# Third-product blocks moved into the second sweep: plan, accumulator opening, partial sums and output order

A Trainium2 kernel in raw Bass, reviewed for correctness before it was run.

## The reference

~~~python
import numpy as np
import jax
import jax.numpy as jnp
def _softmax(x, axis=-1):
    return jax.nn.softmax(x, axis=axis)
def _gelu(x):
    return jax.nn.gelu(x, approximate=True)
def _silu(x):
    return jax.nn.silu(x)
def _sigmoid(x):
    return jax.nn.sigmoid(x)
def _layernorm(x, axis=-1, eps=1e-05):
    m = jnp.mean(x, axis=axis, keepdims=True)
    v = jnp.var(x, axis=axis, keepdims=True)
    return (x - m) / jnp.sqrt(v + eps)
def _scatter_add(tgt, idx, src, axis=0):
    return tgt.at[idx].add(src)
def _segment_sum(src, seg, n):
    return jax.ops.segment_sum(src, seg, n)
kernel_name = 'mk_adj_preln_d2_adj_r2_33d497'
def setup_inputs(seed: int=0):
    np.random.seed(seed)
    _w = jnp.asarray
    def _rec_inputs():
        import jax
        import jax.numpy as jnp
        _gk = jax.random.key(seed)
        x = -0.0005207 + 1.001 * jax.random.normal(jax.random.fold_in(_gk, 1), (8192, 128), jnp.float32)
        _a = jax.random.bernoulli(jax.random.fold_in(_gk, 2), 0.000244141, (8192, 8192))
        _a = jnp.logical_or(_a, jnp.swapaxes(_a, -1, -2))
        _a = jnp.logical_or(_a, jnp.eye(8192, dtype=bool))
        _af = _a.astype(jnp.float32)
        _af = _af * jax.random.uniform(jax.random.fold_in(_gk, 3), (8192, 8192), jnp.float32, 0.05, 1)
        adj = _af
        return (x, adj)
    x, adj = _rec_inputs()
    def _L0_gnn_setup():
        import jax, jax.numpy as jnp
        import numpy as np
        N = 8192
        F_IN = 128
        F_OUT = 128
        key = jax.random.key(seed)
        k1, k2, k3, k4 = jax.random.split(key, 4)
        x = jax.random.normal(k1, (N, F_IN), dtype=jnp.float32)
        adj = jax.random.uniform(k2, (N, N), dtype=jnp.float32)
        bound = 1.0 / np.sqrt(2 * F_IN)
        W = jax.random.uniform(k3, (F_OUT, 2 * F_IN), minval=-bound, maxval=bound, dtype=jnp.float32)
        b = jax.random.uniform(k4, (F_OUT,), minval=-bound, maxval=bound, dtype=jnp.float32)
        return {'x': x, 'adj': adj, 'W': W, 'b': b}
    _L0_gnn_all = _L0_gnn_setup()
    _L0_gnn_in = {k: v for k, v in _L0_gnn_all.items() if k in ('W', 'b')}
    del _L0_gnn_all
    def _L1_gnn_setup():
        import jax, jax.numpy as jnp
        import numpy as np
        N = 4096
        D = 128
        key = jax.random.key(seed)
        kx, ka, kw1, kw2 = jax.random.split(key, 4)
        x = jax.random.normal(kx, (N, D), dtype=jnp.float32)
        A = jax.random.uniform(ka, (N, N), dtype=jnp.float32)
        s = 0.05
        W1 = jax.random.normal(kw1, (D, D), dtype=jnp.float32) * s
        b1 = jnp.zeros((D,), dtype=jnp.float32)
        W2 = jax.random.normal(kw2, (D, D), dtype=jnp.float32) * s
        b2 = jnp.zeros((D,), dtype=jnp.float32)
        return {'x': x, 'A': A, 'W1': W1, 'b1': b1, 'W2': W2, 'b2': b2}
    _L1_gnn_all = _L1_gnn_setup()
    _L1_gnn_in = {k: v for k, v in _L1_gnn_all.items() if k in ('W1', 'b1', 'W2', 'b2')}
    del _L1_gnn_all
    return {'x': x, 'adj': adj, 'L0_gnn_W': _L0_gnn_in['W'], 'L0_gnn_b': _L0_gnn_in['b'], 'L1_gnn_W1': _L1_gnn_in['W1'], 'L1_gnn_b1': _L1_gnn_in['b1'], 'L1_gnn_W2': _L1_gnn_in['W2'], 'L1_gnn_b2': _L1_gnn_in['b2']}
def reference(x, adj, L0_gnn_W, L0_gnn_b, L1_gnn_W1, L1_gnn_b1, L1_gnn_W2, L1_gnn_b2):
    import jax
    import jax.numpy as jnp
    def _L0_gnn_ref(x, adj, W, b):
        import jax, jax.numpy as jnp
        import numpy as np
        N = 8192
        F_IN = 128
        F_OUT = 128
        neigh = adj @ x
        W_self = W[:, :F_IN]
        W_neigh = W[:, F_IN:]
        return x @ W_self.T + neigh @ W_neigh.T + b
    def _L1_gnn_ref(x, A, W1, b1, W2, b2):
        import jax, jax.numpy as jnp
        import numpy as np
        N = 4096
        D = 128
        h = jax.nn.relu(jnp.matmul(A, jnp.matmul(x, W1)) + b1)
        h = jax.nn.relu(jnp.matmul(A, jnp.matmul(h, W2)) + b2)
        return h
    h = jnp.maximum(_layernorm(x, axis=-1), 0.0)
    x = x + _L0_gnn_ref(h, adj, L0_gnn_W, L0_gnn_b)
    h = jnp.maximum(_layernorm(x, axis=-1), 0.0)
    x = x + _L1_gnn_ref(h, adj, L1_gnn_W1, L1_gnn_b1, L1_gnn_W2, L1_gnn_b2)
    return x
_drawn_inputs = setup_inputs
def setup_inputs(seed=0):
    import zlib
    import numpy as np
    out = dict(_drawn_inputs(seed))
    spreads = {'L1_gnn_b1': (0.0, 0.1), 'L1_gnn_b2': (0.0, 0.1)}
    factors = {}
    for name, (base, spread) in spreads.items():
        noise = np.random.default_rng([zlib.crc32(name.encode()), seed]).standard_normal(out[name].shape)
        drawn = base * np.exp(spread * noise) if base else spread * noise
        out[name] = jnp.asarray(drawn.astype(out[name].dtype))
    for name, factor in factors.items():
        out[name] = (out[name] * factor).astype(out[name].dtype)
    return out
~~~

## The kernel before

This version passed the check below.

~~~python
from contextlib import ExitStack
import concourse.bass as bass
from concourse import mybir
F32 = mybir.dt.float32
F32R = mybir.dt.float32r
BF16 = mybir.dt.bfloat16
ALU = mybir.AluOpType
ACT = mybir.ActivationFunctionType
P = 128
N = 8192
F = 128
R = 1024
CHUNKS = N // R
BANK = 512
HALVES = R // BANK
SLABS = R // P
PER_TILE = 2
TILES = SLABS // PER_TILE
DEPTH = 4
HALF = SLABS // 2
EPS = 1e-5
def plan():
    chunks = []
    for i in range(CHUNKS):
        lead, side = (i, 1, False), (0, 1, True)
        if i <= 1:
            runs = [(CHUNKS - i, [lead]), (i, [side])]
        else:
            pairs = min(CHUNKS - i, i)
            runs = [(pairs, [lead, side]), (CHUNKS - i - pairs, [(i + pairs, 1, False)]),
                    (i - pairs, [(pairs, 1, True)])]
        chunks.append((0, i, runs))
    for i in reversed(range(CHUNKS)):
        chunks.append((1, i, [(1, [(i, 1, False)]), (CHUNKS - 1 - i, [(CHUNKS - 1, -1, True)])]))
    for i in reversed(range(CHUNKS)):
        chunks.append((2, i, [(i + 1, [(i, -1, False)])]))
    return [(sweep, i, [run for run in runs if run[0]]) for sweep, i, runs in chunks]
def has_side(runs):
    return any(shared for _, blocks in runs for _, _, shared in blocks)
LEAD = (0, 1, 0)
SIDE = (1, 0, None)
def g_count(sweep, j, of_side):
    which = sweep + (1 if of_side else 0)
    if which == 0:
        return 1 + j
    if which == 1:
        return CHUNKS + 1 + j
    return 3 * CHUNKS - j
def build(nc, adj_t, x_rows, x_t, w0_t, b0, w1, b1, w2, b2, out_t):
    chunks = plan()
    starts = [0]
    for _, _, runs in chunks:
        starts.append(starts[-1] + sum(count * len(blocks) for count, blocks in runs))
    with ExitStack() as ctx:
        def sb(name, shape, dt=F32):
            return ctx.enter_context(nc.sbuf_tensor(name, shape, dt))
        def psum(name, shape):
            return ctx.enter_context(nc.psum_tensor(name, shape, F32))
        def sem(name):
            return ctx.enter_context(nc.semaphore(name))
        x1_dram = nc.dram_tensor("x1_t", [CHUNKS, F, R], F32, kind="Internal").ap()
        lead_acc = psum("lead_acc", [P, 2, R])
        side_acc = psum("side_acc", [P, R])
        work_ps = psum("work_ps", [P, R])
        g_all = sb("g_all", [P, 2, N])
        part = sb("part", [P, N])
        a_ring = sb("a_ring", [P, TILES, PER_TILE, R])
        a_high = sb("a_high", [P, DEPTH, R], F32R)
        a_rest = sb("a_rest", [P, DEPTH, R], F32R)
        g_high = sb("g_high", [P, 2, SLABS, F], F32R)
        g_rest = sb("g_rest", [P, 2, SLABS, F], F32R)
        x_buf = sb("x_buf", [P, 2, R])
        total = sb("total", [P, R])
        squares = sb("squares", [P, R])
        h_buf = sb("h_buf", [P, R])
        h_bufs = (h_buf, squares)
        x_norm = part
        base = g_all[:, 1]
        stats = sb("stats", [P, SLABS, 6])
        mean_var = sb("mean_var", [P, 2, SLABS, 2])
        dev = sb("dev", [P, 2, SLABS])
        inv = sb("inv", [P, SLABS])
        shift = sb("shift", [P, SLABS])
        w0_sb = sb("w0_sb", [P, 2, F])
        w1_sb = sb("w1_sb", [P, F])
        w2_sb = sb("w2_sb", [P, F])
        biases = sb("biases", [P, 3])
        eps_col = sb("eps_col", [P, 1])
        mean_col = sb("mean_col", [P, 1])
        centring = sb("centring", [P, F])
        table_ready = sb("table_ready", [P, 1])
        identity = sb("identity", [P, P])
        zeros = sb("zeros", [P, P], BF16)
        consts_loaded = sem("consts_loaded")
        consts_set = sem("consts_set")
        diagonals = sem("diagonals")
        tile_loaded = [sem(f"tile_loaded{v}") for v in range(TILES)]
        high_ready = sem("high_ready")
        g_high_ready = sem("g_high_ready")
        rest_ready = sem("rest_ready")
        slab_used = sem("slab_used")
        rows_loaded = [sem(f"rows_loaded{i}") for i in range(CHUNKS)]
        x_t_loaded = [sem(f"x_t_loaded{i}") for i in range(CHUNKS)]
        x1_stored = [sem(f"x1_stored{p}") for p in range(2)]
        x1_back = [sem(f"x1_back{p}") for p in range(2)]
        stats_ready = sem("stats_ready")
        var_ready = sem("var_ready")
        dev_ready = sem("dev_ready")
        inv_ready = sem("inv_ready")
        shift_ready = sem("shift_ready")
        rows_normed = sem("rows_normed")
        turned = sem("turned")
        h0_ready = sem("h0_ready")
        centred = sem("centred")
        squares_ready = sem("squares_ready")
        x1_var_ready = sem("x1_var_ready")
        g_product = sem("g_product")
        g_saved = sem("g_saved")
        self_product = sem("self_product")
        base_saved = sem("base_saved")
        sum_ready = sem("sum_ready")
        side_saved = sem("side_saved")
        h_ready = sem("h_ready")
        out_ready = sem("out_ready")
        out_stored = sem("out_stored")
        block = ctx.enter_context(nc.Block())
        def cols(half):
            return slice(half * BANK, (half + 1) * BANK)
        turned_ps, g0_ps, self_ps = work_ps[:], side_acc, lead_acc[:, 1]
        def spread_prologue(steps):
            return {b * SLABS + k: [(step, b + ahead) for step, ahead in todo if b + ahead < CHUNKS]
                    for b in range(CHUNKS) for k, todo in steps.items()}
        def chunk_cols(i):
            return slice(i * R, (i + 1) * R)
        def side_chunks(c):
            return sum(1 for _, _, runs in chunks[:c] if has_side(runs))
        def run_chunk(eng, c, one_block, hooks=None, at_side=None):
            sweep, _, runs = chunks[c]
            hooks = hooks or {}
            n_peeled = max(1 + max(hooks, default=-1) // SLABS, c == 0)
            n, done, side_open = starts[c], 0, False
            for count, blocks in runs:
                t = 0
                while t < count and (done < n_peeled or count - t == 1):
                    for j0, dj, shared in blocks:
                        if shared and at_side and not side_open:
                            at_side()
                            side_open = True
                        one_block(j0 + dj * t, n, shared, g_count(sweep, j0, shared) + t,
                                  {k - done * SLABS: f for k, f in hooks.items()
                                   if done * SLABS <= k < (done + 1) * SLABS})
                        n, done = n + 1, done + 1
                    t += 1
                if t == count:
                    continue
                if at_side and not side_open and any(shared for _, _, shared in blocks):
                    at_side()
                    side_open = True
                with eng.Fori(0, count - t) as k:
                    for q, (j0, dj, shared) in enumerate(blocks):
                        j = k + (j0 + t) if dj > 0 else k * -1 + (j0 - t)
                        one_block(j, k * len(blocks) + (n + q), shared, k + (g_count(sweep, j0, shared) + t), {})
                n += (count - t) * len(blocks)
        @block.sync
        def _(sp):
            def load_block(i, j, n):
                for v in range(TILES):
                    if not (isinstance(n, int) and n == 0):
                        sp.wait_ge(rest_ready, n * SLABS + (PER_TILE * (v + 1) - SLABS))
                    sp.dma_start(a_ring[:, v], adj_t[i, bass.ds(j * TILES + v, 1)].rearrange(
                        "o p s r -> p (o s) r")).then_inc(tile_loaded[v], 16)
            for i in range(3):
                sp.dma_start(x_norm[:, chunk_cols(i)], x_rows[i]).then_inc(rows_loaded[i], 16)
            sp.dma_start(w0_sb[:], w0_t.rearrange("(s p) f -> p s f", p=P)).then_inc(consts_loaded, 16)
            sp.dma_start(w1_sb[:], w1).then_inc(consts_loaded, 16)
            sp.dma_start(w2_sb[:], w2).then_inc(consts_loaded, 16)
            for q, b in enumerate((b0, b1, b2)):
                sp.dma_start(biases[:, q:q + 1], b).then_inc(consts_loaded, 16)
            sp.dma_start(base[:, chunk_cols(0)], x_t[0]).then_inc(x_t_loaded[0], 16)
            for c in range(len(chunks)):
                i = chunks[c][1]
                run_chunk(sp, c, lambda j, n, shared, g_needed, hook: load_block(i, j, n))
        @block.gpsimd
        def _(pool):
            nc.gpsimd.memset(identity[:], 0.0).then_inc(diagonals, 1)
            nc.gpsimd.memset(centring[:], -1.0 / F).then_inc(diagonals, 1)
            pool.wait_ge(diagonals, 2)
            for square, on_diagonal in ((identity, 1.0), (centring, 1.0 - 1.0 / F)):
                nc.gpsimd.affine_select(out=square[:], in_=square[:], compare_op=ALU.not_equal, fill=on_diagonal,
                                        base=0, pattern=[[-1, P]], channel_multiplier=1)
            nc.gpsimd.memset(mean_col[:], 1.0 / F)
            nc.gpsimd.memset(eps_col[:], EPS)
            nc.gpsimd.memset(zeros[:], 0.0).then_inc(consts_set, 1)
            for i in range(1, CHUNKS):
                if i >= 3:
                    pool.dma_start(x_norm[:, chunk_cols(i)], x_rows[i]).then_inc(rows_loaded[i], 16)
                pool.dma_start(base[:, chunk_cols(i)], x_t[i]).then_inc(x_t_loaded[i], 16)
            for i in range(CHUNKS):
                pool.wait_ge(sum_ready, i + 1)
                pool.dma_start(x1_dram[i], x_buf[:, i % 2]).then_inc(x1_stored[i % 2], 16)
            for p in range(2):
                pool.wait_ge(x1_stored[p], 16 * (CHUNKS // 2))
            for e, i in enumerate(reversed(range(CHUNKS))):
                if e < 2:
                    pool.wait_ge(centred, CHUNKS)
                else:
                    pool.wait_ge(out_ready, e - 1)
                pool.dma_start(x_buf[:, i % 2], x1_dram[i]).then_inc(x1_back[i % 2], 16)
                if e >= 1:
                    pool.wait_ge(out_ready, e)
                    pool.dma_start(out_t[i + 1], h_buf[:]).then_inc(out_stored, 16)
            pool.wait_ge(out_ready, CHUNKS)
            pool.dma_start(out_t[0], h_buf[:]).then_inc(out_stored, 16)
            pool.wait_ge(out_stored, 16 * CHUNKS)
        @block.scalar
        def _(act):
            def deviation(k, variances):
                nc.scalar.activation(dev[:, k % 2], variances, ACT.Sqrt, bias=eps_col[:, 0:1]).then_inc(dev_ready, 1)
            def row_deviation(i):
                act.wait_ge(var_ready, i + 1)
                deviation(i, mean_var[:, i % 2, :, 1])
            def norm_rows(i, slabs):
                act.wait_ge(shift_ready, i + 1)
                for s in slabs:
                    rows = x_norm[:, i * R + s * F:i * R + (s + 1) * F]
                    a = nc.scalar.activation(rows, rows, ACT.Relu, bias=shift[:, s:s + 1], scale=inv[:, s:s + 1])
                if s == SLABS - 1:
                    a.then_inc(rows_normed, 1)
            def norm_first_rows(i):
                norm_rows(i, range(HALF))
            def norm_last_rows(i):
                norm_rows(i, range(HALF, SLABS))
            def save_h0(i):
                act.wait_ge(turned, i + 1)
                if i >= 2:
                    act.wait_ge(self_product, i - 1)
                nc.scalar.activation(h_bufs[i % 2][:], turned_ps, ACT.Copy).then_inc(h0_ready, 1)
            def save_g0(i):
                act.wait_ge(g_product, i + 1)
                nc.scalar.activation(g_all[:, 0, chunk_cols(i)], g0_ps[:], ACT.Copy).then_inc(g_saved, 1)
            def relu_and_squares(c):
                act.wait_ge(centred, c + 1)
                nc.scalar.activation(h_buf[:], work_ps[:], ACT.Relu)
                nc.scalar.activation(squares[:], work_ps[:], ACT.Square).then_inc(squares_ready, 1)
            def x1_deviation(c):
                act.wait_ge(x1_var_ready, c + 1)
                deviation(CHUNKS + c, work_ps[:, 0:SLABS])
            def split_block(sweep, j, n, shared, g_needed, hook):
                for u in range(SLABS):
                    if u % PER_TILE == 0:
                        act.wait_ge(tile_loaded[u // PER_TILE], n * 16 + 16)
                    if not (isinstance(n, int) and n == 0) or u >= DEPTH:
                        act.wait_ge(slab_used, n * SLABS + (u + 1 - DEPTH))
                    nc.scalar.activation(a_high[:, u % DEPTH], a_ring[:, u // PER_TILE, u % PER_TILE],
                                         ACT.Copy).then_inc(high_ready, 1)
                    if u % HALF == 0:
                        a, b = (0, 2) if shared else (LEAD[sweep], LEAD[sweep] + 1)
                        if u == 0:
                            act.wait_ge(g_saved, g_needed)
                        nc.scalar.activation(
                            g_high[:, a:b, u:u + HALF].rearrange("p g s f -> p g (s f)"),
                            g_all[:, a:b, bass.ds(j * R + u * F, HALF * F)], ACT.Copy).then_inc(g_high_ready, 1)
                    for step, chunk in hook.get(u, ()):
                        step(chunk)
            def save_side(c):
                sweep, i, runs = chunks[c]
                if has_side(runs):
                    act.wait_ge(slab_used, SLABS * starts[c + 1])
                    if sweep == 1:
                        act.wait_ge(sum_ready, c + 1)
                    nc.scalar.activation(part[:, chunk_cols(i)], side_acc[:], ACT.Copy).then_inc(side_saved, 1)
            def relu(c):
                act.wait_ge(sum_ready, c + 1)
                e = c - 2 * CHUNKS
                if e >= 1:
                    act.wait_ge(out_stored, 16 * e)
                q = chunks[c][0]
                nc.scalar.activation(h_buf[:], total[:], ACT.Relu, bias=biases[:, q:q + 1]).then_inc(h_ready, 1)
            act.wait_ge(consts_set, 1)
            nc.scalar.activation(table_ready[:], eps_col[:], ACT.Sqrt)
            row_deviation(0)
            norm_first_rows(0)
            norm_last_rows(0)
            row_deviation(1)
            norm_first_rows(1)
            norm_last_rows(1)
            save_h0(0)
            row_deviation(2)
            save_g0(0)
            save_h0(1)
            norm_first_rows(2)
            norm_last_rows(2)
            for c in range(len(chunks)):
                sweep = chunks[c][0]
                hooks = {}
                if c == 0:
                    hooks = spread_prologue({2: [(row_deviation, 3)], 3: [(save_g0, 1)],
                                             5: [(norm_first_rows, 3), (save_h0, 2)], 7: [(norm_last_rows, 3)]})
                if c == 1:
                    act.wait_ge(consts_loaded, 16 * 6)
                if 1 <= c < CHUNKS:
                    hooks = {5: [(save_side, c - 1)], 7: [(relu_and_squares, c - 1)], 12: [(x1_deviation, c - 1)]}
                elif c > CHUNKS:
                    hooks = {4: [(relu, c - 1)], 5: [(save_side, c - 1)]}
                if c == CHUNKS:
                    save_side(c - 1)
                    relu_and_squares(c - 1)
                    x1_deviation(c - 1)
                run_chunk(act, c, lambda j, n, shared, g_needed, hook: split_block(
                    sweep, j, n, shared, g_needed, hook), hooks)
            relu(len(chunks) - 1)
        @block.vector
        def _(dve):
            def row_stats(i):
                dve.wait_ge(rows_loaded[i], 16)
                if i:
                    dve.wait_ge(var_ready, i)
                for s in range(SLABS):
                    bn = nc.vector.bn_stats(stats[:, s], x_norm[:, i * R + s * F:i * R + (s + 1) * F])
                bn.then_inc(stats_ready, 1)
                dve.wait_ge(stats_ready, i + 1)
                if i >= 2:
                    dve.wait_ge(dev_ready, i - 1)
                for s in range(SLABS):
                    bn = nc.vector.bn_aggr(mean_var[:, i % 2, s], stats[:, s])
                bn.then_inc(var_ready, 1)
            def invert(k):
                dve.wait_ge(dev_ready, k + 1)
                nc.vector.reciprocal(inv[:], dev[:, k % 2]).then_inc(inv_ready, 1)
                dve.wait_ge(inv_ready, k + 1)
            def row_shift(i):
                if i:
                    dve.wait_ge(rows_normed, i)
                invert(i)
                nc.vector.scalar_tensor_tensor(out=shift[:], in0=mean_var[:, i % 2, :, 0], scalar=-1.0, in1=inv[:],
                                               op0=ALU.mult, op1=ALU.mult).then_inc(shift_ready, 1)
            def add_base(i):
                dve.wait_ge(x_t_loaded[i], 16)
                dve.wait_ge(self_product, i + 1)
                nc.vector.scalar_tensor_tensor(out=base[:, chunk_cols(i)], in0=self_ps,
                                               scalar=biases[:, 0:1], in1=base[:, chunk_cols(i)],
                                               op0=ALU.add, op1=ALU.add).then_inc(base_saved, 1)
            def save_g1(c):
                invert(CHUNKS + c)
                dve.wait_ge(g_product, CHUNKS + c + 1)
                nc.vector.tensor_tensor(
                    g_all[:, 1, chunk_cols(c)].rearrange("p (s f) -> p s f", f=F),
                    work_ps[:].rearrange("p (s f) -> p s f", f=F),
                    inv[:].unsqueeze(2).to_broadcast([P, SLABS, F]), ALU.mult).then_inc(g_saved, 1)
            def save_g2(c):
                dve.wait_ge(g_product, CHUNKS + c + 1)
                nc.vector.tensor_copy(g_all[:, 0, chunk_cols(chunks[c][1])], work_ps[:]).then_inc(g_saved, 1)
            def split_block(sweep, j, n, shared, hook):
                for u in range(SLABS):
                    dve.wait_ge(high_ready, n * SLABS + (u + 1))
                    rest = nc.vector.tensor_tensor(a_rest[:, u % DEPTH], a_ring[:, u // PER_TILE, u % PER_TILE],
                                                   a_high[:, u % DEPTH].bitcast(F32), ALU.subtract)
                    if u % HALF == 0:
                        dve.wait_ge(g_high_ready, n * 2 + (u // HALF + 1))
                        a, b = (0, 2) if shared else (LEAD[sweep], LEAD[sweep] + 1)
                        rest = nc.vector.tensor_tensor(
                            g_rest[:, a:b, u:u + HALF].rearrange("p g s f -> p g (s f)"),
                            g_all[:, a:b, bass.ds(j * R + u * F, HALF * F)],
                            g_high[:, a:b, u:u + HALF].rearrange("p g s f -> p g (s f)").bitcast(F32),
                            ALU.subtract)
                    rest.then_inc(rest_ready, 1)
                    for step, chunk in hook.get(u, ()):
                        step(chunk)
            def finish_sum(c):
                sweep, i, _ = chunks[c]
                dve.wait_ge(slab_used, SLABS * starts[c + 1])
                acc = lead_acc[:, c % 2]
                if sweep == 0:
                    dve.wait_ge(base_saved, CHUNKS)
                    if i >= 2:
                        dve.wait_ge(x1_stored[i % 2], 16 * (i // 2))
                    nc.vector.tensor_tensor(x_buf[:, i % 2], acc, base[:, chunk_cols(i)], ALU.add
                                            ).then_inc(sum_ready, 1)
                elif (sweep == 1 and i == 0) or (sweep == 2 and i == CHUNKS - 1):
                    nc.vector.tensor_copy(total[:], acc).then_inc(sum_ready, 1)
                else:
                    dve.wait_ge(side_saved, side_chunks(CHUNKS) if sweep == 1 else side_chunks(2 * CHUNKS))
                    nc.vector.tensor_tensor(total[:], acc, part[:, chunk_cols(i)], ALU.add).then_inc(sum_ready, 1)
            def result(c):
                e = c - 2 * CHUNKS
                i = chunks[c][1]
                dve.wait_ge(h_ready, CHUNKS + e + 1)
                dve.wait_ge(x1_back[i % 2], 16 * (e // 2 + 1))
                nc.vector.tensor_tensor(h_buf[:], h_buf[:], x_buf[:, i % 2], ALU.add).then_inc(out_ready, 1)
            for i in range(3):
                row_stats(i)
                row_shift(i)
            dve.wait_ge(consts_loaded, 16 * 6)
            add_base(0)
            for c in range(len(chunks)):
                sweep = chunks[c][0]
                hooks = {}
                if c == 0:
                    hooks = spread_prologue({0: [(row_stats, 3)], 4: [(row_shift, 3)], 5: [(add_base, 1)]})
                if 1 <= c < CHUNKS:
                    hooks = {3: [(finish_sum, c - 1)], 15: [(save_g1, c - 1)]}
                elif CHUNKS < c <= 2 * CHUNKS:
                    hooks = {3: [(finish_sum, c - 1)], 7: [(save_g2, c - 1)]}
                elif c > 2 * CHUNKS:
                    hooks = {3: [(finish_sum, c - 1)], 6: [(result, c - 1)]}
                if c == CHUNKS:
                    finish_sum(c - 1)
                    save_g1(c - 1)
                run_chunk(dve, c, lambda j, n, shared, g_needed, hook: split_block(sweep, j, n, shared, hook), hooks)
            finish_sum(len(chunks) - 1)
            result(len(chunks) - 1)
        @block.tensor
        def _(pe):
            def turn(i):
                pe.wait_ge(rows_normed, i + 1)
                if i:
                    pe.wait_ge(h0_ready, i)
                for s in range(SLABS):
                    mm = nc.tensor.transpose(turned_ps[:, s * P:(s + 1) * P],
                                             x_norm[:, i * R + s * F:i * R + (s + 1) * F], identity[:])
                mm.then_inc(turned, 1)
            def g0(i):
                pe.wait_ge(h0_ready, i + 1)
                if i:
                    pe.wait_ge(g_saved, i)
                make_g(g0_ps, h_bufs[i % 2], w0_sb[:, 1])
            def self_term(i):
                if i:
                    pe.wait_ge(base_saved, i)
                for half in range(HALVES):
                    mm = nc.tensor.matmul(self_ps[:, cols(half)], w0_sb[:, 0], h_bufs[i % 2][:, cols(half)],
                                          start=True, stop=True)
                mm.then_inc(self_product, 1)
            def centre(c):
                pe.wait_ge(sum_ready, c + 1)
                pe.wait_ge(g_saved, CHUNKS + c)
                for half in range(HALVES):
                    mm = nc.tensor.matmul(work_ps[:, cols(half)], centring[:], x_buf[:, c % 2, cols(half)],
                                          start=True, stop=True)
                mm.then_inc(centred, 1)
            def x1_variance(c):
                pe.wait_ge(squares_ready, c + 1)
                for s in range(SLABS):
                    mm = nc.tensor.matmul(work_ps[:, s:s + 1], squares[:, s * P:(s + 1) * P], mean_col[:],
                                          start=True, stop=True)
                mm.then_inc(x1_var_ready, 1)
            def make_g(out, h, weights):
                for s in range(SLABS):
                    mm = nc.tensor.matmul(out[:, s * F:(s + 1) * F], h[:, s * P:(s + 1) * P], weights,
                                          start=True, stop=True)
                mm.then_inc(g_product, 1)
            def open_acc(acc):
                for half in range(HALVES):
                    nc.tensor.matmul(acc[:, half * BANK:half * BANK + 2], zeros[:], zeros[:, 0:2],
                                     start=True, stop=False, skip_group_check=True)
            def product_block(c, n, shared, hook):
                sweep = chunks[c][0]
                accs = [(LEAD[sweep], lead_acc[:, c % 2])]
                if shared:
                    accs.append((SIDE[sweep], side_acc[:]))
                for u in range(SLABS):
                    pe.wait_ge(rest_ready, n * SLABS + (u + 1))
                    for g, acc in accs:
                        for w, a in ((g_high, a_high), (g_high, a_rest), (g_rest, a_high)):
                            for half in range(HALVES):
                                mm = nc.tensor.matmul(acc[:, cols(half)], w[:, g, u], a[:, u % DEPTH, cols(half)],
                                                      start=False, stop=False, skip_group_check=True)
                    mm.then_inc(slab_used, 1)
                    for step, chunk in hook.get(u, ()):
                        step(chunk)
            pe.wait_ge(consts_set, 1)
            turn(0)
            pe.wait_ge(consts_loaded, 16 * 6)
            g0(0)
            self_term(0)
            turn(1)
            g0(1)
            def g1(c):
                pe.wait_ge(dev_ready, CHUNKS + c + 1)
                make_g(work_ps, h_buf, w1_sb[:])
            def g2(c):
                pe.wait_ge(h_ready, c - CHUNKS + 1)
                pe.wait_ge(g_saved, CHUNKS + c)
                make_g(work_ps, h_buf, w2_sb[:])
            def open_side(c):
                if side_chunks(c):
                    pe.wait_ge(side_saved, side_chunks(c))
                open_acc(side_acc[:])
            for c in range(len(chunks)):
                hooks = {}
                if c == 0:
                    hooks = spread_prologue({0: [(turn, 2)], 1: [(self_term, 1)], 6: [(g0, 2)]})
                if c == 1:
                    pe.wait_ge(h0_ready, CHUNKS)
                    pe.wait_ge(g_saved, CHUNKS)
                    pe.wait_ge(base_saved, CHUNKS)
                if 1 <= c < CHUNKS:
                    hooks = {2: [(centre, c - 1)], 7: [(x1_variance, c - 1)], 11: [(g1, c - 1)]}
                elif CHUNKS < c <= 2 * CHUNKS:
                    hooks = {3: [(g2, c - 1)]}
                if c == CHUNKS:
                    centre(c - 1)
                    x1_variance(c - 1)
                    g1(c - 1)
                if c >= 2:
                    pe.wait_ge(sum_ready, c - 1)
                open_acc(lead_acc[:, c % 2])
                run_chunk(pe, c, lambda j, n, shared, g_needed, hook: product_block(c, n, shared, hook), hooks,
                          at_side=lambda: open_side(c))
def kernel(x, adj, L0_gnn_W, L0_gnn_b, L1_gnn_W1, L1_gnn_b1, L1_gnn_W2, L1_gnn_b2):
    import numpy as np
    import concourse.bacc as bacc
    from concourse.bass_utils import run_bass_kernel_spmd
    adj_t = np.asarray(adj).reshape(CHUNKS, R, N // (P * PER_TILE), PER_TILE, P).transpose(0, 2, 4, 3, 1)
    arrays = {
        "adj_t": adj_t,
        "x_rows": np.asarray(x).reshape(CHUNKS, SLABS, P, F).transpose(0, 2, 1, 3).reshape(CHUNKS, P, R),
        "x_t": np.asarray(x).reshape(CHUNKS, R, F).transpose(0, 2, 1),
        "w0_t": np.asarray(L0_gnn_W).T,
        "b0": np.asarray(L0_gnn_b).reshape(F, 1),
        "w1": np.asarray(L1_gnn_W1),
        "b1": np.asarray(L1_gnn_b1).reshape(F, 1),
        "w2": np.asarray(L1_gnn_W2),
        "b2": np.asarray(L1_gnn_b2).reshape(F, 1),
    }
    arrays = {k: np.ascontiguousarray(v) for k, v in arrays.items()}
    nc = bacc.Bacc("TRN2", target_bir_lowering=False, num_devices=1)
    ins = [nc.dram_tensor(f"in_{k}", v.shape, mybir.dt.from_np(v.dtype), kind="ExternalInput").ap()
           for k, v in arrays.items()]
    out_t = nc.dram_tensor("out_t", [CHUNKS, F, R], F32, kind="ExternalOutput").ap()
    build(nc, *ins, out_t)
    r = run_bass_kernel_spmd(nc, [{f"in_{k}": v for k, v in arrays.items()}], core_ids=[0])
    return np.ascontiguousarray(r.results[0]["out_t"].transpose(0, 2, 1)).reshape(N, F)
~~~

## The change

The second sweep's shared blocks feed two products and keep TensorE busy, while the third sweep's blocks feed one product and are limited by loading the adjacency. This version takes third-sweep blocks whose `g2` columns already exist and interleaves them with the shared blocks of the second sweep. It accumulates them in the idle half of `lead_acc` and folds them into `part`. The third sweep then runs only what is left, longest rows first, and the `x1` reload and output store follow that order.

~~~diff
--- before.py
+++ after.py
@@ -18,37 +18,48 @@
 TILES = SLABS // PER_TILE
 DEPTH = 4
 HALF = SLABS // 2
 EPS = 1e-5
+LEAD_ONLY, SHARED, EXTRA = "lead", "shared", "extra"
 def plan():
-    chunks = []
+    chunks, extra = [], {}
     for i in range(CHUNKS):
-        lead, side = (i, 1, False), (0, 1, True)
+        lead, side = (i, i, 1, LEAD_ONLY), (i, 0, 1, SHARED)
         if i <= 1:
             runs = [(CHUNKS - i, [lead]), (i, [side])]
         else:
             pairs = min(CHUNKS - i, i)
-            runs = [(pairs, [lead, side]), (CHUNKS - i - pairs, [(i + pairs, 1, False)]),
-                    (i - pairs, [(pairs, 1, True)])]
+            runs = [(pairs, [lead, side]), (CHUNKS - i - pairs, [(i, i + pairs, 1, LEAD_ONLY)]),
+                    (i - pairs, [(i, pairs, 1, SHARED)])]
         chunks.append((0, i, runs))
+    left = list(range(CHUNKS))
     for i in reversed(range(CHUNKS)):
-        chunks.append((1, i, [(1, [(i, 1, False)]), (CHUNKS - 1 - i, [(CHUNKS - 1, -1, True)])]))
-    for i in reversed(range(CHUNKS)):
-        chunks.append((2, i, [(i + 1, [(i, -1, False)])]))
-    return [(sweep, i, [run for run in runs if run[0]]) for sweep, i, runs in chunks]
+        n_shared = CHUNKS - 1 - i
+        rows = max(range(CHUNKS), key=lambda r: (left[r] - i, r))
+        n_extra = max(0, min(left[rows] - i, n_shared - 1, n_shared * 3 // 4))
+        runs = [(1, [(i, i, 1, LEAD_ONLY)]),
+                (n_extra, [(i, CHUNKS - 1, -1, SHARED), (rows, left[rows], -1, EXTRA)]),
+                (n_shared - n_extra, [(i, CHUNKS - 1 - n_extra, -1, SHARED)])]
+        if n_extra:
+            extra[len(chunks)] = (rows, rows < CHUNKS - 1 or left[rows] < rows)
+            left[rows] -= n_extra
+        chunks.append((1, i, runs))
+    for i in sorted(range(CHUNKS), key=lambda r: -left[r]):
+        chunks.append((2, i, [(left[i] + 1, [(i, left[i], -1, LEAD_ONLY)])]))
+    return [(sweep, i, [run for run in runs if run[0]]) for sweep, i, runs in chunks], extra
 def has_side(runs):
-    return any(shared for _, blocks in runs for _, _, shared in blocks)
+    return any(kind == SHARED for _, blocks in runs for _, _, _, kind in blocks)
 LEAD = (0, 1, 0)
 SIDE = (1, 0, None)
-def g_count(sweep, j, of_side):
-    which = sweep + (1 if of_side else 0)
+def g_count(sweep, j, kind):
+    which = sweep + (kind != LEAD_ONLY)
     if which == 0:
         return 1 + j
     if which == 1:
         return CHUNKS + 1 + j
     return 3 * CHUNKS - j
 def build(nc, adj_t, x_rows, x_t, w0_t, b0, w1, b1, w2, b2, out_t):
-    chunks = plan()
+    chunks, extra = plan()
     starts = [0]
     for _, _, runs in chunks:
         starts.append(starts[-1] + sum(count * len(blocks) for count, blocks in runs))
     with ExitStack() as ctx:
@@ -119,8 +130,9 @@
         self_product = sem("self_product")
         base_saved = sem("base_saved")
         sum_ready = sem("sum_ready")
         side_saved = sem("side_saved")
+        extra_saved = sem("extra_saved")
         h_ready = sem("h_ready")
         out_ready = sem("out_ready")
         out_stored = sem("out_stored")
         block = ctx.enter_context(nc.Block())
@@ -133,34 +145,40 @@
         def chunk_cols(i):
             return slice(i * R, (i + 1) * R)
         def side_chunks(c):
             return sum(1 for _, _, runs in chunks[:c] if has_side(runs))
-        def run_chunk(eng, c, one_block, hooks=None, at_side=None):
+        def gs_of(sweep, kind):
+            return {LEAD_ONLY: (LEAD[sweep], LEAD[sweep] + 1), SHARED: (0, 2),
+                    EXTRA: (SIDE[sweep], (SIDE[sweep] or 0) + 1)}[kind]
+        def run_chunk(eng, c, one_block, hooks=None, open_acc=None, after_extra=None):
             sweep, _, runs = chunks[c]
             hooks = hooks or {}
             n_peeled = max(1 + max(hooks, default=-1) // SLABS, c == 0)
-            n, done, side_open = starts[c], 0, False
-            for count, blocks in runs:
+            n, done, opened = starts[c], 0, set()
+            def opening(blocks):
+                for kind in [kind for _, _, _, kind in blocks if kind not in opened]:
+                    opened.add(kind)
+                    if open_acc:
+                        open_acc(kind)
+            for r, (count, blocks) in enumerate(runs):
                 t = 0
-                while t < count and (done < n_peeled or count - t == 1):
-                    for j0, dj, shared in blocks:
-                        if shared and at_side and not side_open:
-                            at_side()
-                            side_open = True
-                        one_block(j0 + dj * t, n, shared, g_count(sweep, j0, shared) + t,
-                                  {k - done * SLABS: f for k, f in hooks.items()
-                                   if done * SLABS <= k < (done + 1) * SLABS})
-                        n, done = n + 1, done + 1
+                late = after_extra if r and runs[r - 1][1][-1][3] == EXTRA else None
+                while t < count and (done < n_peeled or late or count - t == 1):
+                    for block in blocks:
+                        opening([block])
+                        rows, j0, dj, kind = block
+                        hook = late or {k - done * SLABS: f for k, f in hooks.items()
+                                        if done * SLABS <= k < (done + 1) * SLABS}
+                        one_block(rows, j0 + dj * t, n, kind, g_count(sweep, j0, kind) + t, hook)
+                        n, done, late = n + 1, done + 1, None
                     t += 1
                 if t == count:
                     continue
-                if at_side and not side_open and any(shared for _, _, shared in blocks):
-                    at_side()
-                    side_open = True
+                opening(blocks)
                 with eng.Fori(0, count - t) as k:
-                    for q, (j0, dj, shared) in enumerate(blocks):
+                    for q, (rows, j0, dj, kind) in enumerate(blocks):
                         j = k + (j0 + t) if dj > 0 else k * -1 + (j0 - t)
-                        one_block(j, k * len(blocks) + (n + q), shared, k + (g_count(sweep, j0, shared) + t), {})
+                        one_block(rows, j, k * len(blocks) + (n + q), kind, k + (g_count(sweep, j0, kind) + t), {})
                 n += (count - t) * len(blocks)
         @block.sync
         def _(sp):
             def load_block(i, j, n):
@@ -177,10 +195,9 @@
             for q, b in enumerate((b0, b1, b2)):
                 sp.dma_start(biases[:, q:q + 1], b).then_inc(consts_loaded, 16)
             sp.dma_start(base[:, chunk_cols(0)], x_t[0]).then_inc(x_t_loaded[0], 16)
             for c in range(len(chunks)):
-                i = chunks[c][1]
-                run_chunk(sp, c, lambda j, n, shared, g_needed, hook: load_block(i, j, n))
+                run_chunk(sp, c, lambda rows, j, n, kind, g_needed, hook: load_block(rows, j, n))
         @block.gpsimd
         def _(pool):
             nc.gpsimd.memset(identity[:], 0.0).then_inc(diagonals, 1)
             nc.gpsimd.memset(centring[:], -1.0 / F).then_inc(diagonals, 1)
@@ -199,19 +216,19 @@
                 pool.wait_ge(sum_ready, i + 1)
                 pool.dma_start(x1_dram[i], x_buf[:, i % 2]).then_inc(x1_stored[i % 2], 16)
             for p in range(2):
                 pool.wait_ge(x1_stored[p], 16 * (CHUNKS // 2))
-            for e, i in enumerate(reversed(range(CHUNKS))):
+            for e, (_, i, _) in enumerate(chunks[2 * CHUNKS:]):
                 if e < 2:
                     pool.wait_ge(centred, CHUNKS)
                 else:
                     pool.wait_ge(out_ready, e - 1)
-                pool.dma_start(x_buf[:, i % 2], x1_dram[i]).then_inc(x1_back[i % 2], 16)
+                pool.dma_start(x_buf[:, e % 2], x1_dram[i]).then_inc(x1_back[e % 2], 16)
                 if e >= 1:
                     pool.wait_ge(out_ready, e)
-                    pool.dma_start(out_t[i + 1], h_buf[:]).then_inc(out_stored, 16)
+                    pool.dma_start(out_t[chunks[2 * CHUNKS + e - 1][1]], h_buf[:]).then_inc(out_stored, 16)
             pool.wait_ge(out_ready, CHUNKS)
-            pool.dma_start(out_t[0], h_buf[:]).then_inc(out_stored, 16)
+            pool.dma_start(out_t[chunks[-1][1]], h_buf[:]).then_inc(out_stored, 16)
             pool.wait_ge(out_stored, 16 * CHUNKS)
         @block.scalar
         def _(act):
             def deviation(k, variances):
@@ -244,18 +261,18 @@
                 nc.scalar.activation(squares[:], work_ps[:], ACT.Square).then_inc(squares_ready, 1)
             def x1_deviation(c):
                 act.wait_ge(x1_var_ready, c + 1)
                 deviation(CHUNKS + c, work_ps[:, 0:SLABS])
-            def split_block(sweep, j, n, shared, g_needed, hook):
+            def split_block(sweep, j, n, kind, g_needed, hook):
                 for u in range(SLABS):
                     if u % PER_TILE == 0:
                         act.wait_ge(tile_loaded[u // PER_TILE], n * 16 + 16)
                     if not (isinstance(n, int) and n == 0) or u >= DEPTH:
                         act.wait_ge(slab_used, n * SLABS + (u + 1 - DEPTH))
                     nc.scalar.activation(a_high[:, u % DEPTH], a_ring[:, u // PER_TILE, u % PER_TILE],
                                          ACT.Copy).then_inc(high_ready, 1)
                     if u % HALF == 0:
-                        a, b = (0, 2) if shared else (LEAD[sweep], LEAD[sweep] + 1)
+                        a, b = gs_of(sweep, kind)
                         if u == 0:
                             act.wait_ge(g_saved, g_needed)
                         nc.scalar.activation(
                             g_high[:, a:b, u:u + HALF].rearrange("p g s f -> p g (s f)"),
@@ -305,10 +322,10 @@
                 if c == CHUNKS:
                     save_side(c - 1)
                     relu_and_squares(c - 1)
                     x1_deviation(c - 1)
-                run_chunk(act, c, lambda j, n, shared, g_needed, hook: split_block(
-                    sweep, j, n, shared, g_needed, hook), hooks)
+                run_chunk(act, c, lambda rows, j, n, kind, g_needed, hook: split_block(
+                    sweep, j, n, kind, g_needed, hook), hooks)
             relu(len(chunks) - 1)
         @block.vector
         def _(dve):
             def row_stats(i):
@@ -349,16 +366,16 @@
                     inv[:].unsqueeze(2).to_broadcast([P, SLABS, F]), ALU.mult).then_inc(g_saved, 1)
             def save_g2(c):
                 dve.wait_ge(g_product, CHUNKS + c + 1)
                 nc.vector.tensor_copy(g_all[:, 0, chunk_cols(chunks[c][1])], work_ps[:]).then_inc(g_saved, 1)
-            def split_block(sweep, j, n, shared, hook):
+            def split_block(sweep, j, n, kind, hook):
                 for u in range(SLABS):
                     dve.wait_ge(high_ready, n * SLABS + (u + 1))
                     rest = nc.vector.tensor_tensor(a_rest[:, u % DEPTH], a_ring[:, u // PER_TILE, u % PER_TILE],
                                                    a_high[:, u % DEPTH].bitcast(F32), ALU.subtract)
                     if u % HALF == 0:
                         dve.wait_ge(g_high_ready, n * 2 + (u // HALF + 1))
-                        a, b = (0, 2) if shared else (LEAD[sweep], LEAD[sweep] + 1)
+                        a, b = gs_of(sweep, kind)
                         rest = nc.vector.tensor_tensor(
                             g_rest[:, a:b, u:u + HALF].rearrange("p g s f -> p g (s f)"),
                             g_all[:, a:b, bass.ds(j * R + u * F, HALF * F)],
                             g_high[:, a:b, u:u + HALF].rearrange("p g s f -> p g (s f)").bitcast(F32),
@@ -375,19 +392,30 @@
                     if i >= 2:
                         dve.wait_ge(x1_stored[i % 2], 16 * (i // 2))
                     nc.vector.tensor_tensor(x_buf[:, i % 2], acc, base[:, chunk_cols(i)], ALU.add
                                             ).then_inc(sum_ready, 1)
-                elif (sweep == 1 and i == 0) or (sweep == 2 and i == CHUNKS - 1):
+                elif sweep == 1 and i == 0:
                     nc.vector.tensor_copy(total[:], acc).then_inc(sum_ready, 1)
                 else:
                     dve.wait_ge(side_saved, side_chunks(CHUNKS) if sweep == 1 else side_chunks(2 * CHUNKS))
+                    if sweep == 2:
+                        dve.wait_ge(extra_saved, len(extra))
                     nc.vector.tensor_tensor(total[:], acc, part[:, chunk_cols(i)], ALU.add).then_inc(sum_ready, 1)
+            def save_extra(c):
+                rows, begun = extra[c]
+                dve.wait_ge(slab_used, SLABS * (starts[c + 1] - chunks[c][2][-1][0]))
+                where = part[:, chunk_cols(rows)]
+                if begun:
+                    dve.wait_ge(side_saved, side_chunks(c))
+                    add = nc.vector.tensor_tensor(where, lead_acc[:, (c + 1) % 2], where, ALU.add)
+                else:
+                    add = nc.vector.tensor_copy(where, lead_acc[:, (c + 1) % 2])
+                add.then_inc(extra_saved, 1)
             def result(c):
                 e = c - 2 * CHUNKS
-                i = chunks[c][1]
                 dve.wait_ge(h_ready, CHUNKS + e + 1)
-                dve.wait_ge(x1_back[i % 2], 16 * (e // 2 + 1))
-                nc.vector.tensor_tensor(h_buf[:], h_buf[:], x_buf[:, i % 2], ALU.add).then_inc(out_ready, 1)
+                dve.wait_ge(x1_back[e % 2], 16 * (e // 2 + 1))
+                nc.vector.tensor_tensor(h_buf[:], h_buf[:], x_buf[:, e % 2], ALU.add).then_inc(out_ready, 1)
             for i in range(3):
                 row_stats(i)
                 row_shift(i)
             dve.wait_ge(consts_loaded, 16 * 6)
@@ -405,9 +433,10 @@
                     hooks = {3: [(finish_sum, c - 1)], 6: [(result, c - 1)]}
                 if c == CHUNKS:
                     finish_sum(c - 1)
                     save_g1(c - 1)
-                run_chunk(dve, c, lambda j, n, shared, g_needed, hook: split_block(sweep, j, n, shared, hook), hooks)
+                run_chunk(dve, c, lambda rows, j, n, kind, g_needed, hook: split_block(sweep, j, n, kind, hook),
+                          hooks, after_extra={3: [(save_extra, c)]})
             finish_sum(len(chunks) - 1)
             result(len(chunks) - 1)
         @block.tensor
         def _(pe):
@@ -452,13 +481,13 @@
             def open_acc(acc):
                 for half in range(HALVES):
                     nc.tensor.matmul(acc[:, half * BANK:half * BANK + 2], zeros[:], zeros[:, 0:2],
                                      start=True, stop=False, skip_group_check=True)
-            def product_block(c, n, shared, hook):
+            def product_block(c, n, kind, hook):
                 sweep = chunks[c][0]
-                accs = [(LEAD[sweep], lead_acc[:, c % 2])]
-                if shared:
-                    accs.append((SIDE[sweep], side_acc[:]))
+                accs = {LEAD_ONLY: [(LEAD[sweep], lead_acc[:, c % 2])],
+                        SHARED: [(LEAD[sweep], lead_acc[:, c % 2]), (SIDE[sweep], side_acc[:])],
+                        EXTRA: [(SIDE[sweep], lead_acc[:, (c + 1) % 2])]}[kind]
                 for u in range(SLABS):
                     pe.wait_ge(rest_ready, n * SLABS + (u + 1))
                     for g, acc in accs:
                         for w, a in ((g_high, a_high), (g_high, a_rest), (g_rest, a_high)):
@@ -481,12 +510,23 @@
             def g2(c):
                 pe.wait_ge(h_ready, c - CHUNKS + 1)
                 pe.wait_ge(g_saved, CHUNKS + c)
                 make_g(work_ps, h_buf, w2_sb[:])
-            def open_side(c):
-                if side_chunks(c):
-                    pe.wait_ge(side_saved, side_chunks(c))
-                open_acc(side_acc[:])
+            def open_kind(c, kind):
+                if kind == LEAD_ONLY:
+                    if c >= 2:
+                        pe.wait_ge(sum_ready, c - 1)
+                        n_extra = sum(1 for e in extra if e < c)
+                        if n_extra:
+                            pe.wait_ge(extra_saved, n_extra)
+                    open_acc(lead_acc[:, c % 2])
+                elif kind == SHARED:
+                    if side_chunks(c):
+                        pe.wait_ge(side_saved, side_chunks(c))
+                    open_acc(side_acc[:])
+                else:
+                    pe.wait_ge(sum_ready, c)
+                    open_acc(lead_acc[:, (c + 1) % 2])
             for c in range(len(chunks)):
                 hooks = {}
                 if c == 0:
                     hooks = spread_prologue({0: [(turn, 2)], 1: [(self_term, 1)], 6: [(g0, 2)]})
@@ -501,13 +541,10 @@
                 if c == CHUNKS:
                     centre(c - 1)
                     x1_variance(c - 1)
                     g1(c - 1)
-                if c >= 2:
-                    pe.wait_ge(sum_ready, c - 1)
-                open_acc(lead_acc[:, c % 2])
-                run_chunk(pe, c, lambda j, n, shared, g_needed, hook: product_block(c, n, shared, hook), hooks,
-                          at_side=lambda: open_side(c))
+                run_chunk(pe, c, lambda rows, j, n, kind, g_needed, hook: product_block(c, n, kind, hook), hooks,
+                          open_acc=lambda kind: open_kind(c, kind))
 def kernel(x, adj, L0_gnn_W, L0_gnn_b, L1_gnn_W1, L1_gnn_b1, L1_gnn_W2, L1_gnn_b2):
     import numpy as np
     import concourse.bacc as bacc
     from concourse.bass_utils import run_bass_kernel_spmd
~~~

## The check

The check is the build for the chip, then a run in the instruction-level simulator with its race detector on. The run must end, and the outputs must be finite and agree with the reference within bounds. The ways it can end:

A. it passes
B. a data race: two accesses to the same memory (SBUF, PSUM or DRAM) that nothing orders, a PSUM bank conflict among them
C. a semaphore race: a wait that different increments can meet, or an increment or clear that is not ordered with a wait and can change what the wait sees
D. deadlock or hang: instructions wait on each other for ever, whether the build finds the cycle, the simulator stops, or the run times out
E. NaN or inf turns up in an output or on the way
F. wrong values: finite, but they differ from the reference by more than the check allows
G. a read of memory that was never written or still holds another tile's data, or an access out of bounds
H. the build refuses the kernel: no space, an operand or instruction that the hardware rules do not allow, or a check of the builder such as low-precision accumulation
I. the chip stops the program with an error

## The review, before the run

**Plan, worked out.** Extras fall in c=10..15:
- c=10: rows 7, j=7
- c=11: rows 7, j=6,5
- c=12: rows 6, j=6..4
- c=13: rows 5, j=5..3
- c=14: rows 7, j=4..2
- c=15: rows 4, j=4..1

`left` ends as [0,1,2,3,0,2,3,1], so the third sweep visits rows 3,6,2,5,1,7,0,4. Block totals are 64+52+20=136, against 64+36+36 before. Every (row, j) of the third product is covered once: by side (j>i), by an extra, or by the third sweep.

**g2 availability.** Extras satisfy j≥i+1. `g_count` gives 24-j, which is the value `save_g2` brings `g_saved` to for row j. The newest, j=i+1, is saved at slab 7 of the chunk's first block, ahead of any extra. DVE reads `g_all` only after `g_high_ready`, which follows ACT's wait.

**Idle `lead_acc` half.** Extras of chunk c use `lead_acc[:, (c + 1) % 2]`, last read by `finish_sum(c-1)`. `pe.wait_ge(sum_ready, c)` is exactly that read. Chunk c+1 reopens the half after `pe.wait_ge(extra_saved, n_extra)`, which counts the extra of chunk c. Each half is two whole banks, so neither `start=True` clearing nor DVE reads touch a bank PE is writing.

**`save_extra`.** It waits for `SLABS * (starts[c + 1] - chunks[c][2][-1][0])`, the end of the last extra block. `n_shared - 1` in the plan guarantees a following run, and `late` peels its first block even when a loop would otherwise be emitted. The regular hooks sit in block 0 there, so `late or {...}` drops none.

**`part`.**
- Rows 7 have no side in the second sweep, so c=10 copies (`begun` False). `finish_sum(8)` has already read the old contents, and the chain through `sum_ready`, PE and `slab_used` orders it.
- Rows 6, 5 and 4 were written by `save_side` of c=9, 10 and 11. `side_saved >= side_chunks(c)` covers them.
- Repeat additions to rows 7 are ordered through `extra_saved`, PE and `slab_used`.
- The third sweep waits for 14 side saves and 6 extra saves. Dropping the plain-copy case for rows 7 is right, because `part[7]` now holds extras.

**Deadlock.** At slab 3 of the block after the extras, DVE waits for PE to finish blocks whose `rest_ready` increments DVE has already issued. PE's opening of an extra needs `finish_sum(c-1)`, at slab 3 of block 0. Its opening of side needs `save_side(c-1)`, at slab 5 of ACT's block 0. Both precede the blocks concerned. The one-block chunks c=22 and 23 were walked too: `finish_sum` at 3, `relu` at 4 and `result` at 6 need only `slab_used` up to the third slab of the same block.

**Opening and loops.** Every chunk starts with a `LEAD_ONLY` block, so lead is opened before any shared block adds to it. `opening(blocks)` runs before a `Fori`, and `opened` prevents a second clear. Engines may peel differently, but n always comes from `starts`. The local name `block` in `run_chunk` does not disturb the outer one.

**g_high, g_rest, rings.** The slab arithmetic is unchanged. At u=0 ACT has waited for slabs 0..4 of the previous block, and at u=4 for all of it, so an extra may overwrite index 0.

**x_buf and output.** Parity is now by e in the load, the semaphore and `result`. Each parity gets four loads, and the wait `16 * (e // 2 + 1)` matches. Load e waits for `result(e-2)` through `out_ready >= e-1`. Stores take their row from `chunks`, including the last one.

**Numerics and space.** The same fp32 split products are summed in another grouping. One semaphore is added and no memory.

**Least trust:** `save_extra` and the reuse of the idle `lead_acc` half, since PE, ACT and DVE all meet there. The counts above close it.

Chances: A 91%, B 3%, C 1%, D 2%, E 0.5%, F 1%, G 0.5%, H 1%, I 0%.

Forecast: A

## The result

The version passed the check.

## Why

The pass agrees with a reading of the schedule in which each new access has an ordering path. Nothing was run with a part left out, so the slips below are worked out from the code and marked "not run".

**The idle half of `lead_acc`.** An extra in chunk c adds into `lead_acc[:, (c + 1) % 2]`. Its last reader is `finish_sum(c-1)`, and `pe.wait_ge(sum_ready, c)` waits for exactly that. The same order also arrives another way. The shared block just before the extra is opened after `side_saved` reaches `side_chunks(c)`. The last of those saves waits for `sum_ready` at the same count. Indexing PE's opening and products with `c % 2` instead would clear and mix the running lead sum, giving finite wrong values (not run).

**Taking the sum out.** `save_extra` waits for `SLABS * (starts[c + 1] - chunks[c][2][-1][0])`. For c=10, `starts[10]` is 67 and `starts[11]` is 71, and the last run has one block. The wait is therefore 560. DVE stands at slab 3 of block 70 and has issued 564 `rest_ready` increments, so PE can reach 560. Waiting for `SLABS * starts[c + 1]`, which is 568, would hang (not run).

**Reopening the half.** Chunk c+1 opens the half after `pe.wait_ge(extra_saved, n_extra)`. That count needs every hook to be emitted. The third run has two, three and three blocks in c=13, 14 and 15, so only `or late` in the `while` keeps its first block out of the `Fori`. Without it the loop would get an empty hook and `extra_saved` would stop at 3. PE would wait for 4 before opening chunk 14, for ever (not run).

**What `part` holds.** At c=10 the columns of rows 7 still hold the first sweep's side sum, already consumed by `finish_sum(8)`. `begun` is False there, so the extra is copied over it. Adding would carry the old layer's partial into the result (not run). From c=11 on, the columns hold real third-product sums and the code adds. The old plain-copy case for row 7 in the third sweep had to go: six of its eight blocks, j=7 to 2, now sit in `part`.

**Coverage.** For each row, the second sweep's side covers j above i. The extras take j downward from `left`, and the third sweep starts at the lowered `left`. The 16 extras and the 20 remaining blocks make up the 36 that the third sweep had before.

**`x_buf` and the output order.** The third sweep visits rows 3, 6, 2, 5, 1, 7, 0, 4, so row parity no longer alternates. Loads, `x1_back` and `result` all use `e % 2`. From e=2 on, load e waits for `out_ready >= e - 1`, which means `result` of entry e-2 has finished with that slot. With `i % 2`, entry 2 (row 2) would load over entry 1 (row 6) while only entry 0's result was awaited (not run).

**Which waits are essential.** Several look redundant. DVE's `side_saved` wait in `save_extra` repeats what PE awaited before the shared blocks. The `extra_saved` wait in `finish_sum` repeats what PE awaited before opening chunk 16. In the plan, `n_shared * 3 // 4` is never above `n_shared - 1` for one or more shared blocks.

The result does not show which of these waits the race detector needs. It also gives neither the numerical margin nor any gain in speed.

## On a chip

The check looks for PSUM bank conflicts, but it is a simulator run; on the chip a collision of two of PE, ACT and DVE on one bank and quadrant is an error, as the Trainium skill's page "PSUM — Partial Sum Buffer" states. `open_acc` also relies on a two-column `start=True` matmul clearing the written-bits of its whole bank, which that page gives as measured on trn2. Nothing shown is a chip run of this kernel.

## The review in hindsight

The forecast was right. The deciding step was expanding `plan()` into an actual list of extras per chunk. That turned the reuse of the idle half, the `save_extra` count, `begun` and the third sweep's row order into numbers to compare with waits.

One explanation was incomplete. The review wrote that "`n_shared - 1` in the plan guarantees a following run". The neighbouring term `n_shared * 3 // 4` already guarantees it: 2 gives 1, 3 gives 2, and 7 gives 5.

In the same way it presented some explicit waits as what closes a hazard and did not ask whether another chain gives the same order. PE's `side_saved` wait before the shared blocks already covers both the extra's `sum_ready` wait and the `side_saved` wait in `save_extra`. This does not change the verdict. It does mean that the text does not separate the lines the order hangs on, such as `late` in the peel condition, from those that only repeat it.

## What to carry to other kernels

When work moves from one phase to another, expand the generated plan into a table and check that each unit is done exactly once, then match every wait count to a row of it. Where an order that used to alternate is now sorted, recheck every parity-indexed slot and semaphore by position in the sequence. Where a hook signals a semaphore, check that it is emitted in every chunk that a wait counts, including those whose blocks would otherwise go into a runtime loop. Where a buffer is reused for partial sums, ask for each region whether the first write must copy or add.
